# A change to a kernel

A Trainium2 kernel in raw Bass for eight cores. Each change is traced through the code before it is run; then its result is given, and at the end why.

## The inputs

From the reference program:

~~~python
kernel_name = 'mk_prb_d1_jaxref_2048_8f03e5'
def setup_inputs(seed: int = 0):
    np.random.seed(seed)
    _w = jnp.asarray
    def _L0_attn_setup():
        import jax, jax.numpy as jnp
        import numpy as np
        N_HEADS = 16
        D_HEAD = 128
        D_MODEL = 2048
        MAXLEN = 2048
        key = jax.random.key(seed)
        ks = jax.random.split(key, 9)
        b, t = (2, 2048)
        hd = N_HEADS * D_HEAD
        init = 0.02
        return {'x': jax.random.normal(ks[0], (b, t, D_MODEL), dtype=jnp.float32), 'Wq': jax.random.normal(ks[1], (D_MODEL, hd), dtype=jnp.float32) * init, 'bq': jnp.zeros((hd,), dtype=jnp.float32), 'Wk': jax.random.normal(ks[2], (D_MODEL, hd), dtype=jnp.float32) * init, 'bk': jnp.zeros((hd,), dtype=jnp.float32), 'Wv': jax.random.normal(ks[3], (D_MODEL, hd), dtype=jnp.float32) * init, 'bv': jnp.zeros((hd,), dtype=jnp.float32), 'Wo': jax.random.normal(ks[4], (hd, D_MODEL), dtype=jnp.float32) * init, 'bo': jnp.zeros((D_MODEL,), dtype=jnp.float32)}
    _L0_attn_in = _L0_attn_setup()
    def _L0_ffn_setup():
        import jax, jax.numpy as jnp
        import numpy as np
        GROUP_SIZE = 64
        def ternary_quant(w_fp32, g=GROUP_SIZE):
            w = w_fp32.astype(jnp.bfloat16)
            w_g = w.reshape(-1, g)
            scale = jnp.clip(jnp.mean(jnp.abs(w_g), axis=-1, keepdims=True), 1e-08, None)
            q = jnp.clip(jnp.round(w_g / scale), -1, 1)
            w_hat = (q * scale).reshape(w.shape)
            return w + jax.lax.stop_gradient(w_hat - w)
        def rms_norm(x):
            eps = jnp.finfo(x.dtype).eps.astype(jnp.float32)
            xf = x.astype(jnp.float32)
            inv = jax.lax.rsqrt(jnp.mean(xf * xf, axis=-1, keepdims=True) + eps)
            return (xf * inv).astype(x.dtype)
        key = jax.random.key(seed)
        k1, k2, k3 = jax.random.split(key, 3)
        B, S, D = (2, 2048, 2048)
        H = 4 * D
        x = jax.random.normal(k1, (B, S, D), dtype=jnp.float32).astype(jnp.bfloat16)
        w_gate_up = jax.random.normal(k2, (2 * H, D), dtype=jnp.float32) * 0.02
        w_proj = jax.random.normal(k3, (D, H), dtype=jnp.float32) * 0.02
        return {'x': x, 'w_gate_up': w_gate_up, 'w_proj': w_proj}
    _L0_ffn_in = _L0_ffn_setup()
    _d = {
        "L0_attn_x": _L0_attn_in["x"],
        "L0_attn_Wq": _L0_attn_in["Wq"],
        "L0_attn_bq": _L0_attn_in["bq"],
        "L0_attn_Wk": _L0_attn_in["Wk"],
        "L0_attn_bk": _L0_attn_in["bk"],
        "L0_attn_Wv": _L0_attn_in["Wv"],
        "L0_attn_bv": _L0_attn_in["bv"],
        "L0_attn_Wo": _L0_attn_in["Wo"],
        "L0_attn_bo": _L0_attn_in["bo"],
        "L0_ffn_w_gate_up": _L0_ffn_in["w_gate_up"],
        "L0_ffn_w_proj": _L0_ffn_in["w_proj"],
    }
    _x0 = _d["L0_attn_x"]
    _d["L0_attn_x"] = jax.random.normal(jax.random.fold_in(jax.random.key(seed), 1), (4, 2048, 2048), dtype=_x0.dtype)
    del _x0
    return _d
~~~

## The kernel

This version passes the check below. Parts that the changes do not touch are left out, as marked.

~~~python
import numpy as np
import ml_dtypes
import concourse.bass as bass
import concourse.mybir as mybir
from concourse.bass_utils import run_bass_kernel_spmd
BF = ml_dtypes.bfloat16
F32 = mybir.dt.float32
BF16 = mybir.dt.bfloat16
U32 = mybir.dt.uint32
AF = mybir.ActivationFunctionType
AL = mybir.AluOpType
AX = mybir.AxisListType
T = 2048
TQ = 1024
D = 2048
NH = 16
NC_ = 16
FFH = 8192
EPS_LN = 1e-5
EPS_RMS = float(np.finfo(np.float32).eps)
SCL = float(1.0 / np.float32(np.sqrt(np.float64(128))))
BIG = 1.0e30
NGU = 64
NDN = 32
NPR = NGU + NDN
HEAD4 = (("S", 0), ("S", 1), ("S", 2), ("F", 0), ("S", 3), ("S", 4), ("F", 1), ("B", 0),
         ("S", 5), ("F", 2), ("S", 6), ("S", 7), ("A", 0), ("F", 3))
HEAD8 = (("S", 0), ("S", 1), ("F", 0), ("S", 2), ("S", 3), ("F", 1), ("F", 2), ("S", 4), ("F", 3),
         ("B", 0), ("S", 5), ("F", 4), ("S", 6), ("F", 5), ("S", 7), ("F", 6), ("A", 0), ("F", 7))
def pieces(i):
    n = 256 * (i + 1)
    return [n] if i < 4 else [1024, n - 1024]
PIECE0 = [0, 1, 2, 3, 4, 6, 8, 10, 12]
def proj_units():
    units = []
    for b in range(16):
        units += [("V", 0, b), ("V", 1, b)]
    for cc in range(16):
        units += [("Q", cc, 0), ("Q", cc, 1)]
    units += [("K", 0, t) for t in range(4)]
    fills = []
    for h in range(NH):
        k = [("K", h + 1, t) for t in range(4)] if h + 1 < NH else []
        g = {1: 2, 2: 3}.get(h // 4)
        v = [("V", g, 4 * (h % 4) + t) for t in range(4)] if g else []
        f = [u for pair in zip(k, v) for u in pair] if k and v and h % 4 else k + v
        fills.append((len(units), f))
        units += f
    return units, fills
UNITS, FILLS = proj_units()
UNIT_AT = {u: n for n, u in enumerate(UNITS)}
def head_items(h):
    n = len(FILLS[h][1])
    return [x for x in (HEAD8 if n > 4 else HEAD4) if x[0] != "F" or x[1] < n]
def build_nc():
    nc = bass.Bass("TRN2", target_bir_lowering=False, dynamic_dma_scratch_size=8192)
    def din(name, shape, dt=F32):
        return nc.dram_tensor(name, shape, dt, kind="ExternalInput").ap()
# ... lines 59 to 62 left out
    wv_d = din("wv_p", [4, 128, 16 * 512])
    wo_d = din("wo_p", [16, 128, D])
    wf_d = din("wf_p", [NPR, 128, 4096])
    bias_d = din("bias_p", [128, 64])
    mask_d = din("mask_p", [128, 256])
    on4_d = din("on4", [128, 128], BF16)
    out_d = nc.dram_tensor("out", [16, 128, TQ], F32, kind="ExternalOutput").ap()
    acc_d = nc.dram_tensor("accd", [16, 128, TQ], F32, kind="Internal").ap()
    SB = nc.SBUF_PARTITION_SIZE_BYTES
    BASE = 8192 + 512
    KB = 1024
    def at(name, cols, dt, o):
        n = cols * (2 if dt == BF16 else 4)
        assert o >= BASE and o + n <= SB, (name, o, n)
        return nc.alloc_sbuf_tensor_at(name, [128, cols], dt, offset=o)
    o = BASE
    bias = at("bias", 64, F32, o); o += 256
    mask = at("mask", 256, F32, o); o += KB
    on4 = at("on4s", 128, BF16, o); o += 256
    onf = at("onf", 128, F32, o); o += 512
    bqs = at("bqs", 16, F32, o); o += 64
    st = [at("st%d" % i, 24, F32, o + 128 * i) for i in range(2)]; o += 256
    sm = [at("sm%d" % i, 8, F32, o + 32 * i) for i in range(4)]; o += 128
    C2 = o
    silu = [at("silu%d" % i, 512, F32, o + 2 * KB * i) for i in range(2)]; o += 4 * KB
    hsq = at("hsq", 512, F32, o); o += 2 * KB
    acc = at("acc", 1024, F32, o); o += 4 * KB
    gs = at("gs", 256, F32, o); o += KB
    ghi = at("ghi", 256, BF16, o); o += 512
    glo = at("glo", 256, BF16, o); o += 512
    sc = [at("sc%d" % i, 256, BF16, o + 512 * i) for i in range(2)]; o += KB
    RW = o
    w = [at("w%d" % i, 4096, BF16, RW + 8 * KB * i) for i in range(4)]
    a2 = at("a2", 4096, BF16, RW + 32 * KB)
    XO = RW + 40 * KB
    XT = [at("XT_own", 16 * TQ, BF16, XO)]
    HO = XO + 32 * KB
    assert HO + 128 * KB <= SB, (HO, SB)
    Hb = at("Hb", 64 * TQ, BF16, HO)
    V = [at("V%d" % i, 16 * 512, BF16, HO + 16 * KB * i) for i in range(2)]
    PTB = at("PTB", 16 * 512, BF16, HO + 32 * KB)
    WvB = at("WvB", 16 * 512, BF16, HO + 32 * KB)
    WvA = at("WvA", 16 * 512, BF16, HO + 48 * KB)
    XT.append(at("XT_oth", 16 * TQ, BF16, HO + 64 * KB))
    Qb = at("Qb", 16 * TQ, BF16, HO + 96 * KB)
    Xf = [at("Xf%d" % i, D, F32, HO + 96 * KB + 8 * KB * i) for i in range(3)]
    XN = [at("XN%d" % i, D, BF16, HO + 120 * KB + 4 * KB * i) for i in range(2)]
    KT = [at("KT%d" % i, T, BF16, C2 + 4 * KB * i) for i in range(2)]
    Ss = [at("Ss%d" % i, T, F32, RW + 8 * KB * i) for i in range(2)]
    Pb = [at("Pb%d" % i, T, BF16, RW + 16 * KB + 4 * KB * i) for i in range(2)]
    Wk = [at("Wk%d" % i, D, BF16, RW + 24 * KB + 4 * KB * i) for i in range(2)]
    PTA = at("PTA", 8 * 512, BF16, RW + 32 * KB)
    Wq = [at("Wq%d" % i, D, BF16, RW + 4 * KB * i) for i in range(6)]
# ... lines 116 to 121 left out
    PS = nc.alloc_psum_tensor("PS", [128, 4096], F32)
    def bank(n, lo=0, hi=512):
        return PS[:, n * 512 + lo:n * 512 + hi]
    names = ["cst", "misc", "dve", "x_ld0", "x_ld1", "x_ld2", "ln_var", "ln_std", "xn_done",
             "xt_st0", "xt_st1", "pu_mm", "pu_ev", "s_mm", "s_ev", "ex_done", "p_done",
             "pt_st0", "pt_st1", "pv_mm", "o_ev", "om_mm", "om_ev", "g_mm", "red", "hi_done",
             "lo_done", "sc_done", "abs_done", "qt_done", "pr_mm", "gu_mm", "silu_done", "h_done",
             "sq_done", "acc_done", "rms_mm", "rms_std", "inv_done", "dn_mm", "dn_ev",
             "wk_ld0", "wk_ld1", "wv2_ld", "wv3_ld"]
# ... lines 131 to 134 left out
    S = {n: nc.alloc_semaphore(n) for n in names}
    def w_stat(j, u, c):
        k = (u * 16 + c) * 128
        return w[j % 4][:, k:k + 128]
    def pe_unit(e, n):
        kind, a, b = UNITS[n]
        bk = 4 + n % 2
        if n >= 2:
            e.wait_ge(S["pu_ev"], n - 1)
        if kind == "V":
            if a < 2:
                e.wait_ge(S["xt_st%d" % (b % 2)], 16 * (b // 2 + 1))
            else:
                e.wait_ge(S["wv%d_ld" % a], 16)
            wv = WvB if a == 1 else WvA
            xt = XT[b % 2]
            for c in range(16):
                if a < 2 and b == 0 and c % 4 == 0:
                    e.wait_ge(S["wv%s_ld%d" % ("AB"[a], c // 4)], 16)
                ii = e.matmul(bank(bk), xt[:, c * TQ + (b // 2) * 128:c * TQ + (b // 2) * 128 + 128],
                              wv[:, c * 512:(c + 1) * 512], start=(c == 0), stop=(c == 15))
        elif kind == "Q":
            if b == 0:
                e.wait_ge(S["wq_ld%d" % (a % 6)], 16 * (a // 6 + 1))
            for c in range(16):
                mov = XT[b][:, c * TQ:(c + 1) * TQ].rearrange("p (k s) -> p k s", s=128)[:, :, 0:64]
                ii = e.matmul(bank(bk), Wq[a % 6][:, c * 128:(c + 1) * 128], mov,
                              start=(c == 0), stop=(c == 15))
        else:
            if b == 0:
                e.wait_ge(S["wk_ld%d" % (a % 2)], 16 * (a // 2 + 1))
            xt = XT[b // 2]
            for c in range(16):
                k = c * TQ + (b % 2) * 512
                ii = e.matmul(bank(bk), Wk[a % 2][:, c * 128:(c + 1) * 128], xt[:, k:k + 512],
                              start=(c == 0), stop=(c == 15))
        ii.then_inc(S["pu_mm"], 1)
    def pe_logits(e, h, i):
        kt = KT[h % 2]
        q = Qb[:, h * TQ + i * 128:h * TQ + i * 128 + 128]
        if i == 0:
            e.wait_ge(S["pu_ev"], UNIT_AT[("K", h, 3)] + 1)
        col = 0
        for k, n in enumerate(pieces(i)):
            m = 12 * h + PIECE0[i] + k
            if m >= 2:
                e.wait_ge(S["s_ev"], m - 1)
            for lo in range(0, n, 512):
                wd = min(512, n - lo)
                ii = e.matmul(bank(2 * (m % 2) + lo // 512, 0, wd), q,
                              kt[:, col:col + wd], start=True, stop=True)
                col += wd
            ii.then_inc(S["s_mm"], 1)
    def pe_pv(e, h, half):
        g = h // 4
        n = 4 * h + 2 * (half + 1)
        e.wait_ge(S["pu_ev"], UNIT_AT[("V", g, 15)] + 1)
        e.wait_ge(S["pt_st0"], 16 * n)
        e.wait_ge(S["pt_st1"], 16 * n)
        if h:
            e.wait_ge(S["o_ev"], 2 * h - 1 + half)
        last = 7 if half == 0 else 15
        pt = PTB if half else PTA
        for j in range(last + 1):
            i0 = max(0, j // 2 - 4 * half)
            ii = e.matmul(bank(6 + half, i0 * 128, 512),
                          V[g % 2][:, j * 512 + (h % 4) * 128:j * 512 + (h % 4) * 128 + 128],
                          pt[:, j * 512 + i0 * 128:(j + 1) * 512],
                          start=(j == 0), stop=(j == last))
        ii.then_inc(S["pv_mm"], 1)
    def pe_gsum(e, j):
        e.wait_ge(S["hi_done"], j + 1)
        if j >= 2:
            e.wait_ge(S["sc_done"], j - 1)
        e.matmul(bank(6 + j % 2, 0, 256), on4[:, :], ghi[:, :], start=True, stop=False)
        e.wait_ge(S["lo_done"], j + 1)
        e.matmul(bank(6 + j % 2, 0, 256), on4[:, :], glo[:, :], start=False,
                 stop=True).then_inc(S["g_mm"], 1)
    def pe_oproj(e, dd, half, h0, h1):
        for h in range(h0, h1):
            ii = e.matmul(bank(2 * (dd % 3) + half), Wo[dd % 3][:, h * 128:(h + 1) * 128],
                          Qb[:, h * TQ + half * 512:h * TQ + half * 512 + 512],
                          start=(h == 0), stop=(h == 15))
        return ii
    def pe_prog(e):
        for n in range(FILLS[0][0]):
            pe_unit(e, n)
        for h in range(NH):
            for kind, i in head_items(h):
                if kind == "S":
                    pe_logits(e, h, i)
                elif kind == "F":
                    pe_unit(e, FILLS[h][0] + i)
                elif kind == "A":
                    pe_pv(e, h, 0)
                elif h:
                    pe_pv(e, h - 1, 1)
        e.wait_ge(S["o_ev"], 30)
        e.wait_ge(S["pu_ev"], len(UNITS))
        for dd in (2, 0, 1):
            e.wait_ge(S["wo_ld%d" % dd], 16)
            if dd == 0:
                e.wait_ge(S["s_ev"], 12 * NH)
            for half in range(2):
                pe_oproj(e, dd, half, 0, 15)
        pe_pv(e, 15, 1)
        e.wait_ge(S["o_ev"], 32)
        for dd in range(16):
            if dd >= 3:
                e.wait_ge(S["wo_ld%d" % (dd % 3)], 16 * (dd // 3 + 1))
                e.wait_ge(S["om_ev"], 2 * (dd - 3) + 2)
            for half in range(2):
                pe_oproj(e, dd, half, 15 if dd < 3 else 0, 16).then_inc(S["om_mm"], 1)
            if dd == 8:
                pe_gsum(e, 0)
# ... lines 250 to 295 left out
    def act_unit(e, n):
        kind, a, b = UNITS[n]
        bk = 4 + n % 2
        e.wait_ge(S["pu_mm"], n + 1)
        if kind == "V":
            if a >= 2 and b == 0:
                e.wait_ge(S["pv_mm"], 8 * (a - 1))
            ii = e.activation(V[a % 2][:, b * 512:(b + 1) * 512], bank(bk), AF.Copy)
        elif kind == "Q":
            dst = Qb[:, :].rearrange("p (h i c r) -> p h i c r", h=16, i=8, c=16)[:, b::2, :, a, :]
            src = bank(bk).rearrange("p (k r i) -> p k i r", k=8, r=8)
            ii = e.activation(dst, src, AF.Identity, bias=bqs[:, a:a + 1], scale=-SCL)
        else:
            dst = KT[a % 2][:, :].rearrange("p (k s x) -> p k s x", s=2, x=128)
            dst = dst[:, 4 * (b % 2):4 * (b % 2) + 4, b // 2, :]
            src = bank(bk).rearrange("p (k x) -> p k x", x=128)
            ii = e.activation(dst, src, AF.Identity, bias=bias[:, 16 + a:17 + a])
        ii.then_inc(S["pu_ev"], 1)
    def act_std(e, b):
        e.wait_ge(S["ln_var"], b + 1)
        e.activation(sm[b % 2][:, 3:4], sm[b % 2][:, 2:3], AF.Sqrt).then_inc(S["ln_std"], 1)
    def act_exp(e, n):
        h, i = n // 8, n % 8
        nk = 256 * (i + 1)
        e.wait_ge(S["s_ev"], 12 * h + PIECE0[i + 1])
        e.activation(Ss[n % 2][:, 0:nk], Ss[n % 2][:, 0:nk], AF.Exp, bias=sm[n % 2][:, 4:5],
                     scale=-1.0, accum_out=sm[n % 2][:, 5:6]).then_inc(S["ex_done"], 1)
    def act_o(e, h, half):
        e.wait_ge(S["pv_mm"], 2 * h + half + 1)
        e.activation(Qb[:, h * TQ + half * 512:h * TQ + half * 512 + 512], bank(6 + half),
                     AF.Identity, bias=bias[:, 32 + h:33 + h]).then_inc(S["o_ev"], 1)
    def act_abs(e, j):
        e.wait_ge(S["w_ld%d" % (j % 4)], 16 * (j // 4 + 1))
        if j:
            e.wait_ge(S["qt_done"], j)
        e.activation(a2[:, :], w[j % 4][:, :], AF.Abs, scale=2.0).then_inc(S["abs_done"], 1)
    def act_hi(e, j):
        e.wait_ge(S["red"], j + 1)
        if j:
            e.wait_ge(S["g_mm"], j)
        e.activation(ghi[:, :], gs[:, :], AF.Copy).then_inc(S["hi_done"], 1)
    def act_silu(e, n):
        bk = 2 * ((n + 1) % 3)
        e.wait_ge(S["gu_mm"], n + 1)
        if n >= 2:
            e.wait_ge(S["h_done"], n - 1)
        e.activation(silu[n % 2][:, :], bank(bk), AF.Silu).then_inc(S["silu_done"], 1)
    def act_sq(e, n):
        j, half = n // 2, n % 2
# ... lines 345 to 347 left out
        e.activation(hsq[:, :], Hb[:, j * TQ + half * 512:j * TQ + half * 512 + 512],
                     AF.Square).then_inc(S["sq_done"], 1)
    def act_prog(e):
        e.wait_ge(S["cst"], 48)
        e.activation(bqs[:, :], bias[:, 0:16], AF.Copy, scale=-SCL).then_inc(S["misc"], 1)
        e.wait_ge(S["misc"], 1)
        for b in range(4):
            act_std(e, b)
        for b in range(16):
            act_unit(e, 2 * b)
            act_unit(e, 2 * b + 1)
            if b + 4 < 16:
                act_std(e, b + 4)
        for n in range(32, FILLS[0][0]):
            act_unit(e, n)
        for h in range(NH):
            for kind, i in head_items(h):
                if kind == "S":
                    act_exp(e, 8 * h + i)
                elif kind == "F":
                    act_unit(e, FILLS[h][0] + i)
                elif kind == "A":
                    act_o(e, h, 0)
                elif h:
                    act_o(e, h - 1, 1)
        act_o(e, 15, 1)
        act_abs(e, 0)
        act_hi(e, 0)
        act_abs(e, 1)
        act_hi(e, 1)
        for j in range(NGU):
            if j:
                act_silu(e, 2 * j - 1)
            act_hi(e, j + 2)
            if j:
                act_sq(e, 2 * j - 1)
            act_silu(e, 2 * j)
            act_abs(e, j + 2)
            act_sq(e, 2 * j)
        act_silu(e, 2 * NGU - 1)
        act_hi(e, NGU + 2)
        act_sq(e, 2 * NGU - 1)
        act_abs(e, NGU + 2)
        e.wait_ge(S["rms_mm"], 1)
        e.wait_ge(S["dve"], dve_at["eps"])
        for half in range(2):
            ii = e.activation(inv[:, half * 512:(half + 1) * 512], bank(half), AF.Sqrt,
                              bias=sm[2][:, 0:1], scale=1.0 / FFH)
        ii.then_inc(S["rms_std"], 1)
        for j in range(NGU + 3, NPR):
            act_hi(e, j)
            act_abs(e, j)
    chain = [0]
    dve_at = {}
    def own(e, ii):
        ii.then_inc(S["dve"], 1)
        chain[0] += 1
        e.wait_ge(S["dve"], chain[0])
    def dve_ln(e, b):
        xf, s, m = Xf[b % 3], st[b % 2], sm[b % 2]
        e.wait_ge(S["x_ld%d" % (b % 3)], 16 * (b // 3 + 1))
        for k in range(4):
            ii = e.bn_stats(s[:, 6 * k:6 * k + 6], xf[:, k * 512:(k + 1) * 512])
        own(e, ii)
        if b >= 2:
            e.wait_ge(S["xn_done"], b - 1)
        own(e, e.bn_aggr(m[:, 0:2], s[:, :]))
        e.tensor_scalar(m[:, 2:3], m[:, 1:2], EPS_LN, None, AL.add).then_inc(S["ln_var"], 1)
        e.wait_ge(S["ln_std"], b + 1)
        own(e, e.reciprocal(m[:, 6:7], m[:, 3:4]))
        if b >= 2:
            e.wait_ge(S["xt_st%d" % (b % 2)], 16 * (b // 2))
        e.tensor_scalar(XN[b % 2][:, :], xf[:, :], m[:, 0:1], m[:, 6:7], AL.subtract,
                        AL.mult).then_inc(S["xn_done"], 1)
    def dve_evict(e, n):
        h, i = n // 8, n % 8
        s, m = Ss[n % 2], sm[n % 2]
        nk = 256 * (i + 1)
        ps = pieces(i)
        p0 = 12 * h + PIECE0[i]
        start = BIG
        col = 0
        if n >= 2:
            e.wait_ge(S["p_done"], n - 1)
        for k, c in enumerate(ps):
            src = 1024 * ((p0 + k) % 2)
            e.wait_ge(S["s_mm"], p0 + k + 1)
            lastp = k == len(ps) - 1
            c0 = c - 256 if lastp else c
            if lastp:
                ii = e.tensor_tensor(s[:, nk - 256:nk], PS[:, src + c0:src + c], mask[:, :],
                                     AL.add)
            if c0:
                ii = e.tensor_scalar(s[:, col:col + c0], PS[:, src:src + c0], 1.0, start,
                                     AL.mult, AL.min, accum_out=m[:, 6 + k:7 + k])
                start = m[:, 6 + k:7 + k]
            if lastp:
                own(e, ii)
                e.tensor_scalar(s[:, nk - 256:nk], s[:, nk - 256:nk], 1.0, start, AL.mult,
                                AL.min, accum_out=m[:, 4:5]).then_inc(S["s_ev"], 1)
            else:
                ii.then_inc(S["s_ev"], 1)
                e.wait_ge(S["s_ev"], p0 + k + 1)
            col += c
    def dve_norm(e, n):
        nk = 256 * (n % 8 + 1)
        m = sm[n % 2]
        e.wait_ge(S["ex_done"], n + 1)
        own(e, e.reciprocal(m[:, 3:4], m[:, 5:6]))
        if n >= 2:
            e.wait_ge(S["pt_st%d" % (n % 2)], 16 * (n // 2))
        e.tensor_scalar(Pb[n % 2][:, 0:nk], Ss[n % 2][:, 0:nk], m[:, 3:4], None,
                        AL.mult).then_inc(S["p_done"], 1)
    def dve_red(e, j):
        e.wait_ge(S["w_ld%d" % (j % 4)], 16 * (j // 4 + 1))
        if j:
            e.wait_ge(S["lo_done"], j)
            e.wait_ge(S["hi_done"], j)
        e.tensor_reduce(gs[:, :].rearrange("p (u m) -> p u m", u=2),
                        w[j % 4][:, :].rearrange("p (u c m) -> p u m c", u=2, c=16),
                        AX.X, AL.add, apply_absolute_value=True).then_inc(S["red"], 1)
    def dve_scale(e, j):
        e.wait_ge(S["g_mm"], j + 1)
# ... lines 471 to 490 left out
        j, half = n // 2, n % 2
        bk = 2 * ((n + 1) % 3)
# ... lines 493 to 499 left out
        half = n % 2
# ... lines 501 to 504 left out
    def dve_om(e, dd):
        for half in range(2):
            hs = slice(half * 512, (half + 1) * 512)
            e.wait_ge(S["om_mm"], 2 * dd + half + 1)
            if half == 0:
                e.wait_ge(S["xr_ld%d" % (dd % 2)], 16 * (dd // 2 + 1))
                if dd >= 2:
                    e.wait_ge(S["ev_st%d" % (dd % 2)], 16 * (dd // 2))
            e.scalar_tensor_tensor(ev[dd % 2][:, hs], bank(2 * (dd % 3) + half),
                                   bias[:, 48 + dd:49 + dd], xr[dd % 2][:, hs],
                                   AL.add, AL.add).then_inc(S["om_ev"], 1)
    def dve_out(e, dd):
        for half in range(2):
# ... lines 518 to 526 left out
            e.tensor_tensor(ost[dd % 3][:, hs], ost[dd % 3][:, hs], act_[dd % 3][:, hs],
                            AL.add).then_inc(S["dn_ev"], 1)
    def dve_prog(e):
        e.memset(onf[:, :], 1.0)
        own(e, e.memset(sm[2][:, 0:1], EPS_RMS))
        dve_at["eps"] = chain[0]
        e.wait_ge(S["cst"], 48)
        for b in range(16):
            dve_ln(e, b)
        for h in range(NH):
            for kind, i in head_items(h):
                if kind == "S":
                    n = 8 * h + i
                    dve_evict(e, n)
                    if n:
                        dve_norm(e, n - 1)
        dve_norm(e, 127)
        for dd in range(16):
            dve_om(e, dd)
            if dd == 4:
                e.memset(acc[:, :], 0.0).then_inc(S["acc_done"], 1)
                dve_red(e, 0)
            if dd == 8:
                dve_scale(e, 0)
                dve_quant(e, 0)
            if dd == 10:
                dve_red(e, 1)
            if dd == 13:
                dve_scale(e, 1)
        for j in range(NPR):
            if j + 2 < NPR:
                dve_red(e, j + 2)
            if 0 < j <= NGU:
                dve_h(e, 2 * j - 1)
            if j + 1 < NPR:
                dve_quant(e, j + 1)
            if 0 < j <= NGU:
                dve_acc(e, 2 * j - 1)
            if j + 2 < NPR:
                dve_scale(e, j + 2)
            if j < NGU:
                dve_h(e, 2 * j)
                dve_acc(e, 2 * j)
            if j == NGU:
                e.wait_ge(S["rms_std"], 1)
                e.reciprocal(inv[:, :], inv[:, :]).then_inc(S["inv_done"], 1)
            if j > NGU and (j - NGU) % 2 == 0:
                dve_out(e, (j - NGU) // 2 - 1)
        dve_out(e, 15)
    def pool_wk(e, h):
        if h >= 2:
            e.wait_ge(S["pu_mm"], UNIT_AT[("K", h - 2, 3)] + 1)
        e.dma_start(out=Wk[h % 2][:, :], in_=wk_d[h]).then_inc(S["wk_ld%d" % (h % 2)], 16)
    def pool_w(e, j):
        if j >= 4:
            e.wait_ge(S["gu_mm"] if j - 4 < NGU else S["dn_mm"],
                      2 * (j - 4) + 2 if j - 4 < NGU else j - 4 - NGU + 1)
        e.dma_start(out=w[j % 4][:, :].rearrange("p (u n) -> p u n", u=2),
                    in_=wf_d[j].rearrange("p (u n) -> p u n", u=2)).then_inc(
            S["w_ld%d" % (j % 4)], 16)
# ... lines 587 to 591 left out
    def pool_wv(e, tile, g, q, sem):
        e.dma_start(out=tile[:, q * 2048:(q + 1) * 2048],
                    in_=wv_d[g][:, q * 2048:(q + 1) * 2048]).then_inc(S[sem], 16)
    def pool_prog(e):
        for q in range(4):
            pool_wv(e, WvA, 0, q, "wvA_ld%d" % q)
        for q in range(4):
            pool_wv(e, WvB, 1, q, "wvB_ld%d" % q)
        for cc in range(16):
            if cc >= 6:
                e.wait_ge(S["pu_mm"], UNIT_AT[("Q", cc - 6, 1)] + 1)
            e.dma_start(out=Wq[cc % 6][:, :], in_=wq_d[cc]).then_inc(S["wq_ld%d" % (cc % 6)], 16)
        pool_wk(e, 0)
        pool_wk(e, 1)
        for h in range(NH):
            if h == 1:
                e.dma_start(out=WvA[:, :].rearrange("p (u n) -> p u n", u=4),
                            in_=wv_d[2].rearrange("p (u n) -> p u n", u=4)).then_inc(
                    S["wv2_ld"], 16)
            if h == 7:
                e.wait_ge(S["pu_mm"], UNIT_AT[("V", 2, 15)] + 1)
                e.dma_start(out=WvA[:, :].rearrange("p (u n) -> p u n", u=4),
                            in_=wv_d[3].rearrange("p (u n) -> p u n", u=4)).then_inc(
                    S["wv3_ld"], 16)
            if h + 2 < NH:
                pool_wk(e, h + 2)
        e.wait_ge(S["pu_mm"], len(UNITS))
        for dd in range(3):
            e.dma_start(out=Wo[dd][:, :], in_=wo_d[dd]).then_inc(S["wo_ld%d" % dd], 16)
        e.wait_ge(S["p_done"], 128)
        pool_w(e, 0)
        pool_w(e, 1)
        e.wait_ge(S["pt_st0"], 16 * 64)
        e.wait_ge(S["pt_st1"], 16 * 64)
        for dd in range(3, 16):
            e.wait_ge(S["om_mm"], 2 * (dd - 3) + 2)
            e.dma_start(out=Wo[dd % 3][:, :], in_=wo_d[dd]).then_inc(S["wo_ld%d" % (dd % 3)], 16)
            if dd == 8:
# ... lines 630 to 639 left out
    def sp_prog(e):
        e.dma_start(out=bias[:, :], in_=bias_d).then_inc(S["cst"], 16)
        e.dma_start(out=mask[:, :], in_=mask_d).then_inc(S["cst"], 16)
        e.dma_start(out=on4[:, :], in_=on4_d).then_inc(S["cst"], 16)
        for b in range(3):
            e.dma_start(out=Xf[b][:, :], in_=x_d[b]).then_inc(S["x_ld%d" % b], 16)
        for b in range(16):
# ... lines 647 to 652 left out
        for n in range(128):
            h, i = n // 8, n % 8
            half, k = i // 4, i % 4
            nb = 2 * (i + 1)
            e.wait_ge(S["p_done"], n + 1)
            if h and k == 0:
                e.wait_ge(S["pv_mm"], 2 * h - 1 + half)
            pt = (PTB if half else PTA)[:, :].rearrange("p (j q) -> p j q", q=512)
            e.dma_start(out=pt[:, 0:nb, k * 128:(k + 1) * 128], in_=Pb[n % 2][:, 0:nb * 128],
                        transpose=True).then_inc(S["pt_st%d" % (n % 2)], 16)
            if n == 124:
                e.wait_ge(S["pu_mm"], len(UNITS))
                for dd in range(2):
                    e.dma_start(out=xr[dd][:, :], in_=xt_d[dd]).then_inc(S["xr_ld%d" % dd], 16)
        for dd in range(16):
            e.wait_ge(S["om_ev"], 2 * dd + 2)
            e.dma_start(out=acc_d[dd], in_=ev[dd % 2][:, :]).then_inc(S["ev_st%d" % (dd % 2)], 16)
            if dd + 2 < 16:
# ... lines 671 to 688 left out
        def _(v):
            dve_prog(v)
        @block.tensor
        def _(t):
            pe_prog(t)
        @block.scalar
        def _(s):
            act_prog(s)
        @block.gpsimd
        def _(g):
            pool_prog(g)
        @block.sync
        def _(sy):
            sp_prog(sy)
    return nc
def offsets(half):
    c = np.arange(16).reshape(2, 8)
    c = c[::-1] if half else c
    return (16 * np.arange(8)[None, None, :] + c[:, :, None]).reshape(-1)
def host_prep(inputs):
    x = np.asarray(inputs["L0_attn_x"], np.float32)
    def rows(m):
        return np.asarray(m, np.float32).reshape(128, 16, -1)
    def tiles(m, order):
        t = m.reshape(128, 16, -1, 128)[:, :, order, :]
        return np.ascontiguousarray(t.transpose(2, 0, 1, 3)).reshape(len(order), 128, -1)
# ... lines 715 to 724 left out
    wf = np.concatenate([g, p], axis=0)
    bq = np.asarray(inputs["L0_attn_bq"], np.float32).reshape(16, 128)
    bk = np.asarray(inputs["L0_attn_bk"], np.float32).reshape(16, 128)
    bv = np.asarray(inputs["L0_attn_bv"], np.float32).reshape(16, 128)
    bo = np.asarray(inputs["L0_attn_bo"], np.float32).reshape(16, 128)
    on4 = np.kron(np.eye(32), np.ones((4, 4))).astype(BF)
    shared = {}
    for half in range(2):
# ... lines 733 to 735 left out
        later = off[None, :] > off[:, None]
        mask = np.zeros((128, 256), np.float32)
# ... lines 738 to 740 left out
        own = np.concatenate([128 * (2 * i + half) + off for i in range(8)])
        blocks = np.concatenate([128 * h + off for h in heads])
        shared[half] = ({
            "wq_p": tiles(wq, chunks), "wk_p": tiles(wk, heads),
            "wv_p": np.ascontiguousarray(v).reshape(4, 128, -1),
            "wo_p": np.ascontiguousarray(wo[heads].transpose(2, 1, 0, 3)).reshape(16, 128, -1),
            "wf_p": wf, "mask_p": mask, "on4": on4,
            "bias_p": np.ascontiguousarray(
                np.concatenate([bq[chunks], bk[heads], bv[heads], bo], axis=0).T),
        }, own, blocks)
    maps, owns = [], []
    for core in range(8):
        b, half = core // 2, core % 2
        m, own, blocks = shared[half]
# ... lines 755 to 770 left out
~~~

## The check

Each version is built for the chip and then run in the instruction-level simulator with its race detector on. The run must end, and the outputs must be finite and agree with the reference within bounds. A version can fail by a data race, a semaphore race, a deadlock, NaN or inf, wrong values, a read of memory that it has not written, or a refusal by the build. The simulator fills memory that was never written with NaN and refuses most reads of bytes that still belong to an earlier tile.

## Change 1, to the kernel above

~~~diff
--- before.py
+++ after.py
@@ -23,10 +23,7 @@
 NGU = 64
 NDN = 32
 NPR = NGU + NDN
-HEAD4 = (("S", 0), ("S", 1), ("S", 2), ("F", 0), ("S", 3), ("S", 4), ("F", 1), ("B", 0),
-         ("S", 5), ("F", 2), ("S", 6), ("S", 7), ("A", 0), ("F", 3))
-HEAD8 = (("S", 0), ("S", 1), ("F", 0), ("S", 2), ("S", 3), ("F", 1), ("F", 2), ("S", 4), ("F", 3),
-         ("B", 0), ("S", 5), ("F", 4), ("S", 6), ("F", 5), ("S", 7), ("F", 6), ("A", 0), ("F", 7))
+VFILL = (3, 3, 3, 3, 2, 2, 2, 3, 3, 3, 3, 2, 0, 0, 0, 0)
 def pieces(i):
     n = 256 * (i + 1)
     return [n] if i < 4 else [1024, n - 1024]
@@ -38,20 +35,35 @@
     for cc in range(16):
         units += [("Q", cc, 0), ("Q", cc, 1)]
     units += [("K", 0, t) for t in range(4)]
+    later = [("V", g, t) for g in (2, 3) for t in range(16)]
     fills = []
     for h in range(NH):
         k = [("K", h + 1, t) for t in range(4)] if h + 1 < NH else []
-        g = {1: 2, 2: 3}.get(h // 4)
-        v = [("V", g, 4 * (h % 4) + t) for t in range(4)] if g else []
-        f = [u for pair in zip(k, v) for u in pair] if k and v and h % 4 else k + v
+        v, later = later[:VFILL[h]], later[VFILL[h]:]
+        f = [u for pair in zip(k, v) for u in pair] + k[len(v):]
+        if h == 6:
+            f = k + v
         fills.append((len(units), f))
         units += f
     return units, fills
 UNITS, FILLS = proj_units()
 UNIT_AT = {u: n for n, u in enumerate(UNITS)}
 def head_items(h):
-    n = len(FILLS[h][1])
-    return [x for x in (HEAD8 if n > 4 else HEAD4) if x[0] != "F" or x[1] < n]
+    spread = [("F", u, x) for u in range(len(FILLS[h][1])) for x in range(2)]
+    slots = [("S", i, k) for i in range(8) for k in range(len(pieces(i)))]
+    cost = [pieces(i)[k] + 400 for _, i, k in slots]
+    out, done, put = [], 0, 0
+    for n, item in enumerate(slots):
+        out.append(item)
+        done += cost[n]
+        if n in (5, 6) and h:
+            out.append(("B", n - 5, 0))
+        while put < len(spread) * done // sum(cost):
+            out.append(spread[put])
+            put += 1
+        if n == 9:
+            out.append(("A", 0, 0))
+    return out
 def build_nc():
     nc = bass.Bass("TRN2", target_bir_lowering=False, dynamic_dma_scratch_size=8192)
     def din(name, shape, dt=F32):
@@ -64,7 +76,8 @@
     wo_d = din("wo_p", [16, 128, D])
     wf_d = din("wf_p", [NPR, 128, 4096])
     bias_d = din("bias_p", [128, 64])
-    mask_d = din("mask_p", [128, 256])
+    mask_d = din("mask_p", [128, 256], BF16)
+    ident_d = din("ident", [128, 128], BF16)
     on4_d = din("on4", [128, 128], BF16)
     out_d = nc.dram_tensor("out", [16, 128, TQ], F32, kind="ExternalOutput").ap()
     acc_d = nc.dram_tensor("accd", [16, 128, TQ], F32, kind="Internal").ap()
@@ -77,12 +90,13 @@
         return nc.alloc_sbuf_tensor_at(name, [128, cols], dt, offset=o)
     o = BASE
     bias = at("bias", 64, F32, o); o += 256
-    mask = at("mask", 256, F32, o); o += KB
+    mask = at("mask", 256, BF16, o); o += 512
+    ident = at("ident_s", 128, BF16, o); o += 256
     on4 = at("on4s", 128, BF16, o); o += 256
     onf = at("onf", 128, F32, o); o += 512
     bqs = at("bqs", 16, F32, o); o += 64
-    st = [at("st%d" % i, 24, F32, o + 128 * i) for i in range(2)]; o += 256
     sm = [at("sm%d" % i, 8, F32, o + 32 * i) for i in range(4)]; o += 128
+    eps = at("eps", 8, F32, o); o += 32
     C2 = o
     silu = [at("silu%d" % i, 512, F32, o + 2 * KB * i) for i in range(2)]; o += 4 * KB
     hsq = at("hsq", 512, F32, o); o += 2 * KB
@@ -91,7 +105,9 @@
     ghi = at("ghi", 256, BF16, o); o += 512
     glo = at("glo", 256, BF16, o); o += 512
     sc = [at("sc%d" % i, 256, BF16, o + 512 * i) for i in range(2)]; o += KB
+    o = max(o, C2 + 13 * KB + 512)
     RW = o
+    st = [at("st%d" % i, 24, F32, RW + 32 * KB + 128 * i) for i in range(2)]
     w = [at("w%d" % i, 4096, BF16, RW + 8 * KB * i) for i in range(4)]
     a2 = at("a2", 4096, BF16, RW + 32 * KB)
     XO = RW + 40 * KB
@@ -108,8 +124,9 @@
     Xf = [at("Xf%d" % i, D, F32, HO + 96 * KB + 8 * KB * i) for i in range(3)]
     XN = [at("XN%d" % i, D, BF16, HO + 120 * KB + 4 * KB * i) for i in range(2)]
     KT = [at("KT%d" % i, T, BF16, C2 + 4 * KB * i) for i in range(2)]
-    Ss = [at("Ss%d" % i, T, F32, RW + 8 * KB * i) for i in range(2)]
-    Pb = [at("Pb%d" % i, T, BF16, RW + 16 * KB + 4 * KB * i) for i in range(2)]
+    V.append(at("V2", 16 * 512, BF16, RW))
+    Pb = [at("P%d" % i, 1280 + 256 * i, BF16,
+             [C2 + 8 * KB, C2 + 10 * KB + 512, RW + 16 * KB, RW + 20 * KB][i]) for i in range(4)]
     Wk = [at("Wk%d" % i, D, BF16, RW + 24 * KB + 4 * KB * i) for i in range(2)]
     PTA = at("PTA", 8 * 512, BF16, RW + 32 * KB)
     Wq = [at("Wq%d" % i, D, BF16, RW + 4 * KB * i) for i in range(6)]
@@ -123,8 +140,8 @@
     def bank(n, lo=0, hi=512):
         return PS[:, n * 512 + lo:n * 512 + hi]
     names = ["cst", "misc", "dve", "x_ld0", "x_ld1", "x_ld2", "ln_var", "ln_std", "xn_done",
-             "xt_st0", "xt_st1", "pu_mm", "pu_ev", "s_mm", "s_ev", "ex_done", "p_done",
-             "pt_st0", "pt_st1", "pv_mm", "o_ev", "om_mm", "om_ev", "g_mm", "red", "hi_done",
+             "xt_st0", "xt_st1", "pu_mm", "pu_ev", "s_mm", "mx_done", "ex_done", "p_done",
+             "pt_st0", "pt_st1", "pt_st2", "pt_st3", "pv_mm", "o_ev", "om_mm", "om_ev", "g_mm", "red", "hi_done",
              "lo_done", "sc_done", "abs_done", "qt_done", "pr_mm", "gu_mm", "silu_done", "h_done",
              "sq_done", "acc_done", "rms_mm", "rms_std", "inv_done", "dn_mm", "dn_ev",
              "wk_ld0", "wk_ld1", "wv2_ld", "wv3_ld"]
@@ -136,19 +153,19 @@
     def w_stat(j, u, c):
         k = (u * 16 + c) * 128
         return w[j % 4][:, k:k + 128]
-    def pe_unit(e, n):
+    def pe_unit(e, n, c0, c1):
         kind, a, b = UNITS[n]
         bk = 4 + n % 2
-        if n >= 2:
+        if c0 == 0 and n >= 2:
             e.wait_ge(S["pu_ev"], n - 1)
         if kind == "V":
             if a < 2:
                 e.wait_ge(S["xt_st%d" % (b % 2)], 16 * (b // 2 + 1))
-            else:
+            elif b == 0:
                 e.wait_ge(S["wv%d_ld" % a], 16)
             wv = WvB if a == 1 else WvA
             xt = XT[b % 2]
-            for c in range(16):
+            for c in range(c0, c1):
                 if a < 2 and b == 0 and c % 4 == 0:
                     e.wait_ge(S["wv%s_ld%d" % ("AB"[a], c // 4)], 16)
                 ii = e.matmul(bank(bk), xt[:, c * TQ + (b // 2) * 128:c * TQ + (b // 2) * 128 + 128],
@@ -156,52 +173,59 @@
         elif kind == "Q":
             if b == 0:
                 e.wait_ge(S["wq_ld%d" % (a % 6)], 16 * (a // 6 + 1))
-            for c in range(16):
+            for c in range(c0, c1):
                 mov = XT[b][:, c * TQ:(c + 1) * TQ].rearrange("p (k s) -> p k s", s=128)[:, :, 0:64]
                 ii = e.matmul(bank(bk), Wq[a % 6][:, c * 128:(c + 1) * 128], mov,
                               start=(c == 0), stop=(c == 15))
         else:
-            if b == 0:
+            if b == 0 and c0 == 0:
                 e.wait_ge(S["wk_ld%d" % (a % 2)], 16 * (a // 2 + 1))
             xt = XT[b // 2]
-            for c in range(16):
+            for c in range(c0, c1):
                 k = c * TQ + (b % 2) * 512
                 ii = e.matmul(bank(bk), Wk[a % 2][:, c * 128:(c + 1) * 128], xt[:, k:k + 512],
                               start=(c == 0), stop=(c == 15))
-        ii.then_inc(S["pu_mm"], 1)
-    def pe_logits(e, h, i):
+        if c1 == 16:
+            ii.then_inc(S["pu_mm"], 1)
+    def pe_logits(e, h, i, k):
         kt = KT[h % 2]
         q = Qb[:, h * TQ + i * 128:h * TQ + i * 128 + 128]
         if i == 0:
             e.wait_ge(S["pu_ev"], UNIT_AT[("K", h, 3)] + 1)
-        col = 0
-        for k, n in enumerate(pieces(i)):
-            m = 12 * h + PIECE0[i] + k
-            if m >= 2:
-                e.wait_ge(S["s_ev"], m - 1)
-            for lo in range(0, n, 512):
-                wd = min(512, n - lo)
-                ii = e.matmul(bank(2 * (m % 2) + lo // 512, 0, wd), q,
-                              kt[:, col:col + wd], start=True, stop=True)
-                col += wd
-            ii.then_inc(S["s_mm"], 1)
-    def pe_pv(e, h, half):
+        m = 12 * h + PIECE0[i] + k
+        b0 = 2 * (m % 2)
+        n = pieces(i)[k]
+        last = k == len(pieces(i)) - 1
+        if m >= 2:
+            e.wait_ge(S["ex_done"], m - 1)
+        for lo in range(0, n, 512):
+            wd = min(512, n - lo)
+            ii = e.matmul(bank(b0 + lo // 512, 0, wd), q,
+                          kt[:, 1024 * k + lo:1024 * k + lo + wd], start=True,
+                          stop=not (last and lo + wd == n))
+        if last:
+            lo = n - 256
+            ii = e.matmul(bank(b0 + lo // 512, lo % 512, lo % 512 + 256), ident[:, :], mask[:, :],
+                          start=False, stop=True)
+        ii.then_inc(S["s_mm"], 1)
+    def pe_pv(e, h, half, j0, j1):
         g = h // 4
-        n = 4 * h + 2 * (half + 1)
-        e.wait_ge(S["pu_ev"], UNIT_AT[("V", g, 15)] + 1)
-        e.wait_ge(S["pt_st0"], 16 * n)
-        e.wait_ge(S["pt_st1"], 16 * n)
-        if h:
-            e.wait_ge(S["o_ev"], 2 * h - 1 + half)
         last = 7 if half == 0 else 15
+        if j0 == 0:
+            e.wait_ge(S["pu_ev"], UNIT_AT[("V", g, 15)] + 1)
+            for x in range(4):
+                e.wait_ge(S["pt_st%d" % x], 16 * (2 * h + half + 1))
+            if h:
+                e.wait_ge(S["o_ev"], 2 * h - 1 + half)
         pt = PTB if half else PTA
-        for j in range(last + 1):
+        for j in range(j0, j1):
             i0 = max(0, j // 2 - 4 * half)
             ii = e.matmul(bank(6 + half, i0 * 128, 512),
-                          V[g % 2][:, j * 512 + (h % 4) * 128:j * 512 + (h % 4) * 128 + 128],
+                          V[g % 3][:, j * 512 + (h % 4) * 128:j * 512 + (h % 4) * 128 + 128],
                           pt[:, j * 512 + i0 * 128:(j + 1) * 512],
                           start=(j == 0), stop=(j == last))
-        ii.then_inc(S["pv_mm"], 1)
+        if j1 == last + 1:
+            ii.then_inc(S["pv_mm"], 1)
     def pe_gsum(e, j):
         e.wait_ge(S["hi_done"], j + 1)
         if j >= 2:
@@ -218,26 +242,26 @@
         return ii
     def pe_prog(e):
         for n in range(FILLS[0][0]):
-            pe_unit(e, n)
+            pe_unit(e, n, 0, 16)
         for h in range(NH):
-            for kind, i in head_items(h):
+            for kind, i, k in head_items(h):
                 if kind == "S":
-                    pe_logits(e, h, i)
+                    pe_logits(e, h, i, k)
                 elif kind == "F":
-                    pe_unit(e, FILLS[h][0] + i)
+                    pe_unit(e, FILLS[h][0] + i, 8 * k, 8 * k + 8)
                 elif kind == "A":
-                    pe_pv(e, h, 0)
-                elif h:
-                    pe_pv(e, h - 1, 1)
+                    pe_pv(e, h, 0, 0, 8)
+                else:
+                    pe_pv(e, h - 1, 1, 8 * i, 8 * i + 8)
         e.wait_ge(S["o_ev"], 30)
         e.wait_ge(S["pu_ev"], len(UNITS))
         for dd in (2, 0, 1):
             e.wait_ge(S["wo_ld%d" % dd], 16)
             if dd == 0:
-                e.wait_ge(S["s_ev"], 12 * NH)
+                e.wait_ge(S["ex_done"], 12 * NH)
             for half in range(2):
                 pe_oproj(e, dd, half, 0, 15)
-        pe_pv(e, 15, 1)
+        pe_pv(e, 15, 1, 0, 16)
         e.wait_ge(S["o_ev"], 32)
         for dd in range(16):
             if dd >= 3:
@@ -298,9 +322,9 @@
         bk = 4 + n % 2
         e.wait_ge(S["pu_mm"], n + 1)
         if kind == "V":
-            if a >= 2 and b == 0:
-                e.wait_ge(S["pv_mm"], 8 * (a - 1))
-            ii = e.activation(V[a % 2][:, b * 512:(b + 1) * 512], bank(bk), AF.Copy)
+            if a == 3 and b == 0:
+                e.wait_ge(S["pv_mm"], 8)
+            ii = e.activation(V[a % 3][:, b * 512:(b + 1) * 512], bank(bk), AF.Copy)
         elif kind == "Q":
             dst = Qb[:, :].rearrange("p (h i c r) -> p h i c r", h=16, i=8, c=16)[:, b::2, :, a, :]
             src = bank(bk).rearrange("p (k r i) -> p k i r", k=8, r=8)
@@ -314,12 +338,19 @@
     def act_std(e, b):
         e.wait_ge(S["ln_var"], b + 1)
         e.activation(sm[b % 2][:, 3:4], sm[b % 2][:, 2:3], AF.Sqrt).then_inc(S["ln_std"], 1)
-    def act_exp(e, n):
-        h, i = n // 8, n % 8
-        nk = 256 * (i + 1)
-        e.wait_ge(S["s_ev"], 12 * h + PIECE0[i + 1])
-        e.activation(Ss[n % 2][:, 0:nk], Ss[n % 2][:, 0:nk], AF.Exp, bias=sm[n % 2][:, 4:5],
-                     scale=-1.0, accum_out=sm[n % 2][:, 5:6]).then_inc(S["ex_done"], 1)
+    def act_exp(e, h, i, k):
+        n = 8 * h + i
+        p = 12 * h + PIECE0[i] + k
+        c, m = pieces(i)[k], sm[n % 4]
+        if k == 0 and n >= 4:
+            e.wait_ge(S["pt_st%d" % (n % 4)], 16 * (n // 4))
+        e.wait_ge(S["mx_done"], p + 1)
+        if k:
+            e.activation(m[:, 5:6], m[:, 0:1], AF.Exp, bias=m[:, 2:3], scale=-1.0)
+        e.activation(Pb[n % 4][:, 1024 * k:1024 * k + c],
+                     PS[:, 1024 * (p % 2):1024 * (p % 2) + c], AF.Exp,
+                     bias=m[:, 2 * k:2 * k + 1], scale=-1.0,
+                     accum_out=m[:, 3 + k:4 + k]).then_inc(S["ex_done"], 1)
     def act_o(e, h, half):
         e.wait_ge(S["pv_mm"], 2 * h + half + 1)
         e.activation(Qb[:, h * TQ + half * 512:h * TQ + half * 512 + 512], bank(6 + half),
@@ -348,7 +379,7 @@
         e.activation(hsq[:, :], Hb[:, j * TQ + half * 512:j * TQ + half * 512 + 512],
                      AF.Square).then_inc(S["sq_done"], 1)
     def act_prog(e):
-        e.wait_ge(S["cst"], 48)
+        e.wait_ge(S["cst"], 64)
         e.activation(bqs[:, :], bias[:, 0:16], AF.Copy, scale=-SCL).then_inc(S["misc"], 1)
         e.wait_ge(S["misc"], 1)
         for b in range(4):
@@ -361,14 +392,15 @@
         for n in range(32, FILLS[0][0]):
             act_unit(e, n)
         for h in range(NH):
-            for kind, i in head_items(h):
+            for kind, i, k in head_items(h):
                 if kind == "S":
-                    act_exp(e, 8 * h + i)
+                    act_exp(e, h, i, k)
                 elif kind == "F":
-                    act_unit(e, FILLS[h][0] + i)
+                    if k:
+                        act_unit(e, FILLS[h][0] + i)
                 elif kind == "A":
                     act_o(e, h, 0)
-                elif h:
+                elif i:
                     act_o(e, h - 1, 1)
         act_o(e, 15, 1)
         act_abs(e, 0)
@@ -392,7 +424,7 @@
         e.wait_ge(S["dve"], dve_at["eps"])
         for half in range(2):
             ii = e.activation(inv[:, half * 512:(half + 1) * 512], bank(half), AF.Sqrt,
-                              bias=sm[2][:, 0:1], scale=1.0 / FFH)
+                              bias=eps[:, 0:1], scale=1.0 / FFH)
         ii.then_inc(S["rms_std"], 1)
         for j in range(NGU + 3, NPR):
             act_hi(e, j)
@@ -419,45 +451,35 @@
             e.wait_ge(S["xt_st%d" % (b % 2)], 16 * (b // 2))
         e.tensor_scalar(XN[b % 2][:, :], xf[:, :], m[:, 0:1], m[:, 6:7], AL.subtract,
                         AL.mult).then_inc(S["xn_done"], 1)
-    def dve_evict(e, n):
+    def dve_min(e, h, i, k):
+        n = 8 * h + i
+        p = 12 * h + PIECE0[i] + k
+        m = sm[n % 4]
+        if k == 0 and n >= 4:
+            e.wait_ge(S["p_done"], n - 3)
+        e.wait_ge(S["s_mm"], p + 1)
+        ii = e.tensor_reduce(m[:, k:k + 1], PS[:, 1024 * (p % 2):1024 * (p % 2) + pieces(i)[k]],
+                             AX.X, AL.min)
+        if k:
+            own(e, ii)
+            ii = e.tensor_tensor(m[:, 2:3], m[:, 0:1], m[:, 1:2], AL.min)
+        ii.then_inc(S["mx_done"], 1)
+    def dve_norm(e, n):
         h, i = n // 8, n % 8
-        s, m = Ss[n % 2], sm[n % 2]
-        nk = 256 * (i + 1)
-        ps = pieces(i)
-        p0 = 12 * h + PIECE0[i]
-        start = BIG
-        col = 0
-        if n >= 2:
-            e.wait_ge(S["p_done"], n - 1)
-        for k, c in enumerate(ps):
-            src = 1024 * ((p0 + k) % 2)
-            e.wait_ge(S["s_mm"], p0 + k + 1)
-            lastp = k == len(ps) - 1
-            c0 = c - 256 if lastp else c
-            if lastp:
-                ii = e.tensor_tensor(s[:, nk - 256:nk], PS[:, src + c0:src + c], mask[:, :],
-                                     AL.add)
-            if c0:
-                ii = e.tensor_scalar(s[:, col:col + c0], PS[:, src:src + c0], 1.0, start,
-                                     AL.mult, AL.min, accum_out=m[:, 6 + k:7 + k])
-                start = m[:, 6 + k:7 + k]
-            if lastp:
-                own(e, ii)
-                e.tensor_scalar(s[:, nk - 256:nk], s[:, nk - 256:nk], 1.0, start, AL.mult,
-                                AL.min, accum_out=m[:, 4:5]).then_inc(S["s_ev"], 1)
-            else:
-                ii.then_inc(S["s_ev"], 1)
-                e.wait_ge(S["s_ev"], p0 + k + 1)
-            col += c
-    def dve_norm(e, n):
-        nk = 256 * (n % 8 + 1)
-        m = sm[n % 2]
-        e.wait_ge(S["ex_done"], n + 1)
-        own(e, e.reciprocal(m[:, 3:4], m[:, 5:6]))
-        if n >= 2:
-            e.wait_ge(S["pt_st%d" % (n % 2)], 16 * (n // 2))
-        e.tensor_scalar(Pb[n % 2][:, 0:nk], Ss[n % 2][:, 0:nk], m[:, 3:4], None,
-                        AL.mult).then_inc(S["p_done"], 1)
+        nk, m, pb = 256 * (i + 1), sm[n % 4], Pb[n % 4]
+        e.wait_ge(S["ex_done"], 12 * h + PIECE0[i + 1])
+        if i < 4:
+            own(e, e.reciprocal(m[:, 7:8], m[:, 3:4]))
+            e.tensor_scalar(pb[:, 0:nk], pb[:, 0:nk], m[:, 7:8], None, AL.mult).then_inc(
+                S["p_done"], 1)
+        else:
+            own(e, e.scalar_tensor_tensor(m[:, 6:7], m[:, 3:4], m[:, 5:6], m[:, 4:5], AL.mult,
+                                          AL.add))
+            own(e, e.reciprocal(m[:, 7:8], m[:, 6:7]))
+            own(e, e.tensor_tensor(m[:, 1:2], m[:, 7:8], m[:, 5:6], AL.mult))
+            e.tensor_scalar(pb[:, 1024:nk], pb[:, 1024:nk], m[:, 7:8], None, AL.mult)
+            e.tensor_scalar(pb[:, 0:1024], pb[:, 0:1024], m[:, 1:2], None, AL.mult).then_inc(
+                S["p_done"], 1)
     def dve_red(e, j):
         e.wait_ge(S["w_ld%d" % (j % 4)], 16 * (j // 4 + 1))
         if j:
@@ -528,18 +550,17 @@
                             AL.add).then_inc(S["dn_ev"], 1)
     def dve_prog(e):
         e.memset(onf[:, :], 1.0)
-        own(e, e.memset(sm[2][:, 0:1], EPS_RMS))
+        own(e, e.memset(eps[:, 0:1], EPS_RMS))
         dve_at["eps"] = chain[0]
-        e.wait_ge(S["cst"], 48)
+        e.wait_ge(S["cst"], 64)
         for b in range(16):
             dve_ln(e, b)
         for h in range(NH):
-            for kind, i in head_items(h):
+            for kind, i, k in head_items(h):
                 if kind == "S":
-                    n = 8 * h + i
-                    dve_evict(e, n)
-                    if n:
-                        dve_norm(e, n - 1)
+                    dve_min(e, h, i, k)
+                    if k == 0 and (h or i):
+                        dve_norm(e, 8 * h + i - 1)
         dve_norm(e, 127)
         for dd in range(16):
             dve_om(e, dd)
@@ -598,17 +619,18 @@
         for q in range(4):
             pool_wv(e, WvB, 1, q, "wvB_ld%d" % q)
         for cc in range(16):
+            if cc == 10:
+                e.wait_ge(S["pu_mm"], 32)
+                e.dma_start(out=WvA[:, :].rearrange("p (u n) -> p u n", u=4),
+                            in_=wv_d[2].rearrange("p (u n) -> p u n", u=4)).then_inc(
+                    S["wv2_ld"], 16)
             if cc >= 6:
                 e.wait_ge(S["pu_mm"], UNIT_AT[("Q", cc - 6, 1)] + 1)
             e.dma_start(out=Wq[cc % 6][:, :], in_=wq_d[cc]).then_inc(S["wq_ld%d" % (cc % 6)], 16)
         pool_wk(e, 0)
         pool_wk(e, 1)
         for h in range(NH):
-            if h == 1:
-                e.dma_start(out=WvA[:, :].rearrange("p (u n) -> p u n", u=4),
-                            in_=wv_d[2].rearrange("p (u n) -> p u n", u=4)).then_inc(
-                    S["wv2_ld"], 16)
-            if h == 7:
+            if h == 4:
                 e.wait_ge(S["pu_mm"], UNIT_AT[("V", 2, 15)] + 1)
                 e.dma_start(out=WvA[:, :].rearrange("p (u n) -> p u n", u=4),
                             in_=wv_d[3].rearrange("p (u n) -> p u n", u=4)).then_inc(
@@ -621,8 +643,8 @@
         e.wait_ge(S["p_done"], 128)
         pool_w(e, 0)
         pool_w(e, 1)
-        e.wait_ge(S["pt_st0"], 16 * 64)
-        e.wait_ge(S["pt_st1"], 16 * 64)
+        for x in range(4):
+            e.wait_ge(S["pt_st%d" % x], 16 * 32)
         for dd in range(3, 16):
             e.wait_ge(S["om_mm"], 2 * (dd - 3) + 2)
             e.dma_start(out=Wo[dd % 3][:, :], in_=wo_d[dd]).then_inc(S["wo_ld%d" % (dd % 3)], 16)
@@ -640,6 +662,7 @@
     def sp_prog(e):
         e.dma_start(out=bias[:, :], in_=bias_d).then_inc(S["cst"], 16)
         e.dma_start(out=mask[:, :], in_=mask_d).then_inc(S["cst"], 16)
+        e.dma_start(out=ident[:, :], in_=ident_d).then_inc(S["cst"], 16)
         e.dma_start(out=on4[:, :], in_=on4_d).then_inc(S["cst"], 16)
         for b in range(3):
             e.dma_start(out=Xf[b][:, :], in_=x_d[b]).then_inc(S["x_ld%d" % b], 16)
@@ -658,8 +681,8 @@
             if h and k == 0:
                 e.wait_ge(S["pv_mm"], 2 * h - 1 + half)
             pt = (PTB if half else PTA)[:, :].rearrange("p (j q) -> p j q", q=512)
-            e.dma_start(out=pt[:, 0:nb, k * 128:(k + 1) * 128], in_=Pb[n % 2][:, 0:nb * 128],
-                        transpose=True).then_inc(S["pt_st%d" % (n % 2)], 16)
+            e.dma_start(out=pt[:, 0:nb, k * 128:(k + 1) * 128], in_=Pb[n % 4][:, 0:nb * 128],
+                        transpose=True).then_inc(S["pt_st%d" % (n % 4)], 16)
             if n == 124:
                 e.wait_ge(S["pu_mm"], len(UNITS))
                 for dd in range(2):
@@ -744,7 +767,8 @@
             "wq_p": tiles(wq, chunks), "wk_p": tiles(wk, heads),
             "wv_p": np.ascontiguousarray(v).reshape(4, 128, -1),
             "wo_p": np.ascontiguousarray(wo[heads].transpose(2, 1, 0, 3)).reshape(16, 128, -1),
-            "wf_p": wf, "mask_p": mask, "on4": on4,
+            "wf_p": wf, "mask_p": mask.astype(BF), "ident": np.eye(128).astype(BF),
+            "on4": on4,
             "bias_p": np.ascontiguousarray(
                 np.concatenate([bq[chunks], bk[heads], bv[heads], bo], axis=0).T),
         }, own, blocks)
~~~

### Trace

1. The diff in order.
   - `VFILL`, `proj_units`, `head_items`: V groups 2 and 3 are respread over heads 0 to 11; units are issued in two halves between logit pieces.
   - `mask` becomes BF16, `ident` and `eps` are new; `st` moves to RW+32K. `Ss` goes, `V2` sits at RW, and `Pb` becomes four tiles.
   - Semaphores: `s_ev` goes; `mx_done`, `pt_st2` and `pt_st3` come.
   - PE: the mask is added by an identity matmul; units and PV are split.
   - ACT: Exp reads PSUM per piece and writes `Pb`. DVE: `dve_min` and a two-factor `dve_norm`.
   - Pool: the `wv2` load moves to cc 10, the `wv3` load from h 7 to h 4.
   - SP: ident load, transposes over four `Pb` slots. Host: BF16 mask and ident.

2. Space. BASE is 8704. The constants are 256+512+256+256+512+64+128+32 = 2016, so C2 = 10720. The old block of 13312 is raised to 13824 by `max`, so RW = 24544. HO = 24544+73728 = 98272, and the end is 98272+131072 = 229344. The Trainium skill gives 224 KiB per partition, 229376, so 32 bytes remain. C2 and RW are multiples of 32, which suits the transposes' alignment.

3. Overlays. `Pb0` holds 1280 columns (i 0 and 4), 2560 B from C2+8K; `Pb1` holds 1536 columns and ends at C2+13.5K, the new bound. `Pb2` and `Pb3` lie on Wq4 and Wq5, `V2` on Wq0 to Wq3. Does ACT write `V2` while Wq is still read? The first group-2 unit follows every Q unit on PE and ACT waits its `pu_mm`; matmuls complete in program order, so the Wq reads are finished. `st` under `PTA`: the first transpose waits `p_done`, long after LN. `w0` and `w1` cover `V2` but wait `p_done` 128, after head 11's PV.

4. Logits. For i=0, `start=True` over columns 0:256 with stop off, then the identity matmul with `start=False` onto the same 256 columns. For n=768 the last 256 columns are bank 1, 0:256; for n=1024 they are bank 1, 256:512. All were just written, so the mask adds. Query scaling is negative, so min with a positive mask is the right sense. Closed.

5. Softmax hand-offs. Piece p uses banks 0-1 or 2-3. DVE waits `s_mm` p+1, ACT waits `mx_done` p+1, PE waits `ex_done` m-1 before reusing the pair. No two engines meet on a bank here. Piece 0 uses m0; piece 1 uses m2 = min(m0, m1), guarded by `own`; m5 = exp(m2-m0) corrects the first sum. `dve_norm` forms m3·m5+m4, reciprocates it, and scales the first 1024 columns by m7·m5. The algebra holds. Reuse of `sm[n%4]` waits `p_done` n-3; reuse of `Pb[n%4]` waits `pt_st` 16·(n//4).

6. PV hand-offs. Is there a cycle among B, transposes and exps? B of head h waits all transposes of head h-1, `pt_st` 32h. The last of these follows `dve_norm(8h-1)`, which DVE issues after `dve_min(8h)`, the first slot of the head. B comes after slots 5 and 6. The transpose for i=4 waits `pv_mm` 2h, met by that B. No cycle here. A after slot 9 needs only i 0 to 3.

7. Group 2 and 3 placement. The cumulative `VFILL` counts are 3, 6, 9, 12, 14, 16, 18, 21, 24, 27, 30, 32. So group 2 fills heads 0 to 5, and ("V",2,15) lies in head 5. Group 3 begins in head 6 and ends in head 11, before its use at head 12. Its first eviction into V slot 0 waits `pv_mm` 8, heads 0 to 3, met during head 4. The early `wv2` load waits `pu_mm` 32, all thirty-two V units of groups 0 and 1, so WvA is free.

8. The `wv3` load. Pool now runs, at h=4, `e.wait_ge(S["pu_mm"], UNIT_AT[("V", 2, 15)] + 1)`, then the load, and only then `pool_wk(e, h + 2)`, which is `pool_wk(e, 6)`. Does anything before ("V",2,15) on PE need Wk of head 6? For h=5, `k` is K(6,0..3) and `v` is V(2,14), V(2,15), so the zip gives K(6,0), V(2,14), K(6,1), V(2,15), then K(6,2), K(6,3).

9. PE at K(6,0) has b=0 and c0=0, so it waits `wk_ld0` ≥ 16·(6//2+1) = 64. Increments to `wk_ld0` come from even heads: 0 before the loop, 2 at h=0, 4 at h=2. That is 48. The fourth is `pool_wk(e, 6)`, behind Pool's wait at h=4. Pool waits for V(2,15), which PE reaches two units after K(6,0). PE waits for Wk 6, which Pool issues after its wait.

10. Could another queue break this? `Wk` is loaded only by `pool_wk` in the printed code, and the loop stands printed whole; the omitted `pool_prog` lines come later. Moreover PE runs its units in list order. `pu_mm` at that moment reaches only UNIT_AT[K(6,0)], three short of the threshold. In the old schedule V(2,15) fell in head 7 beside K(8,·), whose load went out at h=6, ahead of the h=7 wait; the move to h=4 removes that lead. The special `if h == 6: f = k + v` orders only head 6 and does not touch head 5.

11. Remaining places. `cst` is awaited at 64 with four loads on it. `pool_prog` awaits each `pt_st` at 512 = 16·32, the right count for 128 transposes over four. The `eps` column is memset and chained before its late read. Parts of `host_prep` and `sp_prog` are left out, and nothing rests on them.

12. Weighing. The riskiest data accesses, `V2` over Wq and the `Pb` reuse, are ordered by the lines above. The cycle of steps 8 and 9 depends on no timing: every schedule should reach head 5 with PE on `wk_ld0` 64 and Pool on `pu_mm`, and neither can advance. The forecast is a deadlock in head 5, with no fault found that would be met before it.

Verdict before the run: it deadlocks (chance of passing: 3 in 100).

### Result

The version deadlocked.

~~~text
DeadlockException: Deadlock detected!
simulate(): machine quiescent with 5 timeline(s) still parked — deadlock:
  Core 0: PE waits for PL, PL waits for PE.
  Core 0: PE is stuck at I-6226 (EventSemaphore, just before kernel.py:186): wk_ld0 (Sem143) is 48 and must be >= 64. PL I-17882 (DMACopy, kernel.py:600) would add 16, but comes 3 instructions after I-17879, where PL is stuck; 4 more instructions would add to it.
  Core 0: PL is stuck at I-17879 (EventSemaphore, just before kernel.py:635): pu_mm (Sem111) is 102 and must be >= 106. PE I-6246 (Matmult, kernel.py:186) would add 1, but comes 20 instructions after I-6226, where PE is stuck; 57 more instructions would add to it.
  Core 0: ACT is stuck at I-15936 (EventSemaphore, just before kernel.py:350): mx_done (Sem114) is 62 and must be >= 63. DVE I-825 (TensorReduce, kernel.py:461) would add 1, but comes 1 instruction after I-824, where DVE is stuck; 129 more instructions would add to it.
  Core 0: SP is stuck at I-18556 (EventSemaphore, just before kernel.py:684): p_done (Sem116) is 41 and must be >= 42. DVE I-829 (TensorScalarPtr, kernel.py:473) would add 1, but comes 5 instructions after I-824, where DVE is stuck; 86 more instructions would add to it.
  Core 0: DVE is stuck at I-824 (EventSemaphore, just before kernel.py:461): s_mm (Sem113) is 62 and must be >= 63. PE I-6238 (Matmult, kernel.py:208) would add 1, but comes 12 instructions after I-6226, where PE is stuck; 129 more instructions would add to it.
~~~

## Trying a fix

Steps 8 and 9 found it. PE stands at K(6,0), `wk_ld0` 48 against 64; Pool stands at the wait for V(2,15), `pu_mm` 102 against 106, three instructions before the Wk load. Moving the `wv3` load to `h == 4` did it; `h == 5` restores the lead.

~~~diff
--- before.py
+++ after.py
@@ -631,5 +631,5 @@
         pool_wk(e, 1)
         for h in range(NH):
-            if h == 4:
+            if h == 5:
                 e.wait_ge(S["pu_mm"], UNIT_AT[("V", 2, 15)] + 1)
                 e.dma_start(out=WvA[:, :].rearrange("p (u n) -> p u n", u=4),
~~~

`pool_wk(e, 6)` now precedes the wait and needs only K(4,3), done in head 3, so PE can reach V(2,15). `pool_wk(e, 7)` follows the `wv3` load, but K(7,0) comes only in head 6, after V(2,15), and V(3,0) follows it. No count or address changes. The risk is a second fault after head 5, such as `Pb0` beneath `acc` or an overlay in left-out lines; the printed waits order those that can be read. Chance of passing: 88 in 100.

The patched version passed the check.

The pass confirms that `h == 5` cures the deadlock in the simulator; the patched version was not run on a chip. One condition changed and no order was added beyond the need. The `wv3` load still waits for V(2,15), a unit of head 5, and the only wait that now comes newly ahead of it, K(4,3) in `pool_wk(e, 6)`, is met in head 3. The rest of the change is kept. The run met no second fault; it did not test the left-out overlays singly. No other place to mend shows in the printed code.

## Why change 1 failed

The rule is in the code: an in-order queue may not wait for work that needs a load which the same queue issues later. Before the change, the load for the K units that share a head with ("V", 2, 15) stood ahead of Pool's wait for that unit. A chip would hang too: the Trainium skill's page on debugging hangs names unsatisfiable semaphore waits as a cause.

The trace in hindsight. The forecast was right, and steps 8 and 9 decided it. Step 9 is false where "PE reaches two units after K(6,0)": V(2,15) is unit 105 and K(6,0) unit 102, so three units. Step 10 is false in "three short of the threshold": 102 against 106 is four short. Neither slip alters the cycle. The patched version settles the doubts on space, the `Pb` and `V2` overlays, the mask matmul and the softmax hand-offs for the simulator, since it differs from the failing one in one line.

To carry over. When units are respread over heads or a load is moved within an in-order queue, check that each wait ahead of a load names a unit that the waited-on engine can reach without that load or any later one on the same queue.
